# A change to a kernel

A Trainium2 kernel in raw Bass. Each change is traced through the code before it is run; then its result is given, and at the end why.

## The inputs

The reference program's inputs, by name, type and shape:

~~~text
x: float32 [64, 256, 256]
ctx_768: float32 [64, 77, 192]
L0_xattn_Wq: float32 [256, 512]
L0_xattn_Wk: float32 [192, 512]
L0_xattn_Wv: float32 [192, 512]
L0_xattn_Wo: float32 [512, 256]
L0_xattn_bo: float32 [256]
L0_ffn_sim_matrix: float32 [256, 16]
L0_ffn_gates: float32 [16]
L0_ffn_q_proj: float32 [16, 256, 64]
L0_ffn_k_proj: float32 [16, 256, 64]
L0_ffn_v_proj: float32 [16, 256, 64]
L0_ffn_o_proj: float32 [16, 64, 256]
~~~

## The kernel

This version passes the check below. Parts that the changes do not touch are left out, as marked.

~~~python
import concourse.bass as bass
from concourse import mybir
from concourse.alu_op_type import AluOpType as ALU
from contextlib import ExitStack
F32 = mybir.dt.float32
F32R = mybir.dt.float32r
U32 = mybir.dt.uint32
ACT = mybir.ActivationFunctionType
AX = mybir.AxisListType
def xattn_moe_kernel(nc, x, ctx_in, Wq, Wk, Wv, Wo, bo, sim_matrix, gates, q_proj, k_proj, v_proj, o_proj, out, rw_dram):
    B, T, C = x.shape
    NC, DC = ctx_in.shape[1:]
    P = 128
    NT = T // P
    CC = C // P
    INNER = Wq.shape[1]
    D = 64
    H = INNER // D
    HC = INNER // P
    GB = 3
    GROUPS = (B + GB - 1) // GB
    KEYS = GB * NC
    KP = KEYS + KEYS % 2
    TK = KP // 2
# ... lines 25 to 27 left out
    E = sim_matrix.shape[1]
    QKV = 3 * D
    EP = E // 2
# ... lines 31 to 33 left out
    SCALE = D ** -0.5
    MASKED = -1e30
    BIG = 3e38
# ... lines 37 to 48 left out
    assert len(A_ORDER) % A_BANKS == 0
    B_XT, B_QKV = 0, 2
    B_FILLS, B_BANKS = B_QKV + NT * EP, 3
    C_QK, C_S, C_PT, C_PV = 0, 1, 2, 3
    assert B_FILLS % B_BANKS == 0
    HB = H // 2
    def b_at(n, fill):
        return B_FILLS * n + fill + 1
# ... lines 57 to 63 stand in the diff
        return per_batch * n + which + 1
    def on(n):
        return 0 <= n < B
    def job(i, slot):
# ... lines 68 to 75 left out
    with es:
        def sb(name, shape, dt=F32):
            return es.enter_context(nc.sbuf_tensor(name, shape, dt))
        def split(name, shape):
            return sb(name + "_hi", shape, F32R), sb(name + "_lo", shape, F32R)
        def sem(name):
            return es.enter_context(nc.semaphore(name))
# ... lines 83 to 90 left out
        sig = sb("sig", [P, E])
# ... lines 92 to 94 left out
        iota = sb("iota", [P, E])
        xt = sb("xt", [P, NT, C])
        xb = sb("xb", [P, NT, C])
        probs = sb("probs", [P, NT, HN])
        xn = probs[:, :, :].rearrange("p t c -> p (t c)")[:, 0:NT * C].rearrange("p (t c) -> p t c", t=NT)
        x2_first = sb("x2_first", [P, NT, C])
        late_tiles = sb("late_tiles", [P, 2 * NT * C + T])
        x2_tiles = [x2_first, *[late_tiles[:, k * NT * C:(k + 1) * NT * C].rearrange("p (t c) -> p t c", t=NT) for k in range(2)]]
        aT2 = late_tiles[:, 2 * NT * C:]
        stats = [sb(f"stats{k}", [P, NT, 6]) for k in (1, 2)]
        mv = [sb(f"mv{k}", [P, NT, 2]) for k in (1, 2)]
# ... lines 106 to 111 stand in the diff
        both = sb("both", [P, 2, 2, KP], F32R)
        only = sb("only", [P, 2, 2, KP], F32R)
        draft = sb("draft", [P, 2, 4 * C], F32R)
        gq = sb("gq", [P, HC, CC, 2, 2 * NC], F32R)
# ... lines 116 to 122 left out
        rw_all = sb("rw_all", [P, EP, T])
        z = sb("z", [P, NT, E])
# ... lines 125 to 136 left out
        rw = sb("rw", [P, NT, E])
        acc = sb("acc", [P, NT, 2, QKV])
# ... lines 139 to 146 left out
        x2n = mix[:, 2:2 + NT, :]
# ... lines 148 to 159 left out
        def bank_b(fill):
            return banks_b[fill % B_BANKS]
# ... lines 162 to 164 left out
        xt_fill, xt_hi, xt_evac = sem("xt_fill"), sem("xt_hi"), sem("xt_evac")
        s_fill = sem("s_fill")
        pt_fill, pt_hi, pt_evac = sem("pt_fill"), sem("pt_hi"), sem("pt_evac")
        y_fill, y_evac = sem("y_fill"), sem("y_evac")
        ct_fill, ct_hi, ct_evac = sem("ct_fill"), sem("ct_hi"), sem("ct_evac")
        kv_fill, kv_hi, kv_evac = sem("kv_fill"), sem("kv_hi"), sem("kv_evac")
        g_fill, g_hi, g_evac = sem("g_fill"), sem("g_hi"), sem("g_evac")
        u_fill, u_hi, u_evac = sem("u_fill"), sem("u_hi"), sem("u_evac")
        g_in, u_in = sem("g_in"), sem("u_in")
        draft_out = [sem(f"draft_out{k}") for k in range(2)]
        wq_fill, wq_hi = sem("wq_fill"), sem("wq_hi")
        b_fill, b_hi, b_evac = sem("b_fill"), sem("b_hi"), sem("b_evac")
        rT_fill, y2_fill, y2_evac = sem("rT_fill"), sem("y2_fill"), sem("y2_evac")
        c_fill, c_hi, c_evac = sem("c_fill"), sem("c_hi"), sem("c_evac")
        x_in, ct_in, y_out = sem("x_in"), sem("ct_in"), sem("y_out")
        ln_stats = [sem(f"ln_stats{k}") for k in (1, 2)]
        ln_var = [sem(f"ln_var{k}") for k in (1, 2)]
        ln_pow = [sem(f"ln_pow{k}") for k in (1, 2)]
        ln_done = [sem(f"ln_done{k}") for k in (1, 2)]
        rn_step = sem("rn_step")
        xb_ready = sem("xb_ready")
        s_max_ready, p_exp, p_sum_ready, p_ready = sem("s_max_ready"), sem("p_exp"), sem("p_sum_ready"), sem("p_ready")
        top_ready, idx_ready = sem("top_ready"), sem("idx_ready")
        pool_step = sem("pool_step")
        g_ready, e_ready, w_ready, w_sum_ready = sem("g_ready"), sem("e_ready"), sem("w_ready"), sem("w_sum_ready")
        rw_ready, qkv_ready, v2_ready = sem("rw_ready"), sem("qkv_ready"), sem("v2_ready")
        rwT_ready, rwT_out, rw_all_in, aT2_ready = sem("rwT_ready"), sem("rwT_out"), sem("rw_all_in"), sem("aT2_ready")
        p2_exp, p2_sum_ready, p2_ready = sem("p2_exp"), sem("p2_sum_ready"), sem("p2_ready")
        mix_ready, mix_hi, mix_lo = sem("mix_ready"), sem("mix_hi"), sem("mix_lo")
# ... lines 194 to 199 stand in the diff
        sim_raw, sim_sq = [setup[:, P + k * CC * E:P + (k + 1) * CC * E].rearrange("p (a b) -> p a b", a=CC) for k in range(2)]
        sim_n, half_e, iota_i = [setup[:, P + (2 * CC + k) * E:P + (2 * CC + k + 1) * E] for k in range(3)]
        iota_i = iota_i.bitcast(mybir.dt.int32)
        g_dram = nc.dram_tensor("g_dram", (GROUPS, GB, P, HC * CC * 2 * 2 * NC), F32, kind="Internal").ap()
# ... lines 204 to 206 left out
        SP_COLS = EP * T // 2
        stage = [*[mix[:, k * EP // 2:(k + 1) * EP // 2, :].rearrange("p a b -> p (a b)") for k in range(2)],
                 late_tiles[:, 0:SP_COLS]]
        SLOTS = len(stage)
        E4 = E // 4
        def proj_piece(cc, quarter):
# ... lines 213 to 216 left out
            hi, lo = [t[:, cc, E + e0 * QKV:E + e1 * QKV] for t in wqkv]
# ... lines 218 to 228 left out
        def chunked_piece(dst, src, n):
            cols = n * src.shape[2]
            hi, lo = [t.rearrange("p a b -> p (a b)") for t in dst]
            return ([(lambda s: s[:, 0:cols].rearrange("p (a b) -> p a b", a=n), src)], hi,
                    [(lo, hi, slice(0, P), slice(0, cols))])
        def context_piece(dst, src):
            hi, lo = dst
            return ([(lambda s: s[:, 0:INNER], src[0:P, :]), (lambda s: s[0:D, INNER:2 * INNER], src[P:DC, :]),
                     (lambda s: s[D:P, INNER:2 * INNER], src[P:DC, :])], hi[:, :, :].rearrange("p a b -> p (a b)"),
                    [(lo[:, :], hi[:, 0, :], slice(0, P), slice(0, INNER)),
                     (hi[D:P, 1, :], hi[D:P, 1, :], slice(D, P), slice(INNER, 2 * INNER))])
        wo2_rows = o_proj.rearrange("(a e) d b -> (e d) a b", e=2)
        PIECES = [
# ... lines 242 to 246 left out
            *[chunked_piece([t[:, k * EP // 2:(k + 1) * EP // 2, :] for t in wo2],
                            wo2_rows[:, k * EP // 2:(k + 1) * EP // 2, :], EP // 2) for k in range(2)],
        ]
        W_K, W_Q, W_V, W_O, W_QKV, W_O2 = 0, 2, 3, 5, (7, 9, 11, 13), 15
        assert len(PIECES) == W_O2 + 1 and all(piece[1] is None or piece[1].shape[1] <= SP_COLS for piece in PIECES)
# ... lines 252 to 258 stand in the diff
            def load_x(n):
                if n:
                    sp.wait_ge(xb_ready, at(1, n - 1, 0))
                    sp.wait_ge(ln_done[0], at(NT, n - 1, NT - 1))
                sp.dma_start(xt[:, :, :], x[n, :, :].rearrange("(t p) c -> p t c", p=P)).then_inc(x_in, 16)
# ... lines 264 to 279 left out
            def store_u(gm, f):
                hc, slot = f // 2, f % 2
# ... lines 282 to 287 left out
            def load_g(n):
                gm, b = n // GB, n % GB
                for k in range(2):
                    sp.wait_ge(draft_out[k], stored(gm) + 16 * (H // 2))
                if n:
                    sp.wait_ge(s_fill, at(2 * NT, n - 1, 3))
                sp.dma_start(gq[:, :, :, :, :].rearrange("p a b c d -> p (a b c d)").bitcast(F32), g_dram[gm, b, :, :]).then_inc(g_in, 16)
            def load_u(n):
                gm, b = n // GB, n % GB
                for k in range(2):
                    sp.wait_ge(draft_out[k], stored(gm + 1))
                if n:
                    sp.wait_ge(y_fill, at(1, n - 1, 0))
                full = (PC - 1) * P
                sp.dma_start(uo[:, 0:PC - 1, :, :].rearrange("p a b c -> p a (b c)").bitcast(F32),
                             u_dram[gm, b, 0:full, :].rearrange("(a p) x -> p a x", p=P)).then_inc(u_in, 16)
                sp.dma_start(uo[0:REST, PC - 1, :, :].rearrange("p b c -> p (b c)").bitcast(F32),
                             u_dram[gm, b, full:HN, :]).then_inc(u_in, 16)
# ... lines 306 to 312 left out
            def load_weights(pieces):
                for k in pieces:
                    if k >= SLOTS:
                        sp.wait_ge(wt_ready, k - SLOTS + 1)
                    for view, src in PIECES[k][0]:
                        sp.dma_start(view(stage[k % SLOTS]), src).then_inc(wt_in[k % SLOTS], 16)
            load_weights(range(0, 1))
            load_x(0)
            load_weights(range(1, 4))
            load_ctx(1)
            load_weights(range(4, 6))
            def step(i):
                def turn(slot):
                    if job(i, slot):
# ... lines 327 to 329 left out
                        elif kind == "u":
                            store_u(gm, f)
                if i % 3 == 2 and i // 3 + 3 < GROUPS:
                    load_ctx(i // 3 + 3)
# ... lines 334 to 343 stand in the diff
                turn("E2")
                turn("E3")
                turn("M1")
                turn("M2")
                turn("M3")
                if i % 3 != 1 and on(i + 2):
                    load_u(i + 2)
                turn("L1")
                turn("L2")
            for hc, pieces in enumerate(((6,), (7, 8), (9,), (10, 11))):
# ... lines 354 to 363 stand in the diff
        @block.tensor
        def _(pe):
            def product(dst, lhs, rhs, start=True, stop=True):
                nc.tensor.matmul(dst, lhs[1], rhs[0], start=start, stop=False)
                nc.tensor.matmul(dst, lhs[0], rhs[1], start=False, stop=False)
                return nc.tensor.matmul(dst, lhs[0], rhs[0], start=False, stop=stop)
            def part(pair, *at_):
                return [t[at_] for t in pair]
            def freed(slot, i):
                for back in range(A_BANKS, 3 * len(A_ORDER), A_BANKS):
                    place = A_ORDER.index(slot) - back
                    held, at_step = A_ORDER[place % len(A_ORDER)], i + place // len(A_ORDER)
                    if held[:2] == "PT":
                        if on(at_step + 1):
# ... lines 378 to 387 left out
                    elif job(at_step, held):
                        return taken(*job(at_step, held))
                last = [opening for opening in OPENING if bank_job(0, *opening) is bank_a(slot)][-1]
                return taken(0, *last)
            def taken(gm, kind, f):
                if kind == "ct":
                    pe.wait_ge(ct_evac, at(1, gm, 0))
                elif kind == "k":
                    pe.wait_ge(kv_evac, at(H, gm, f))
                elif kind == "v":
                    pe.wait_ge(kv_evac, at(H, gm, HC + f))
                elif kind == "g":
                    pe.wait_ge(g_evac, at(H, gm, f))
                else:
# ... lines 402 to 408 stand in the diff
            def weights(n, piece):
                if n == 0:
                    pe.wait_ge(wt_ready, piece + 1)
            def a_xT(n):
                pe.wait_ge(ln_done[0], at(NT, n, NT - 1))
                for cc in range(CC):
                    for t in range(NT):
                        last = nc.tensor.transpose(bank_a("XT")[:, cc * T + t * P:cc * T + (t + 1) * P],
                                                   xn[:, t, cc * P:(cc + 1) * P], ident[:, :])
                last.then_inc(xt_fill, 1)
# ... lines 419 to 433 left out
            def j_k(gm, hc):
# ... lines 435 to 437 left out
                context_product(bank_job(gm, "k", hc)[:, keys], wk, slice(hc * P, (hc + 1) * P), keys).then_inc(kv_fill, 1)
            def j_v(gm, hc):
                weights(gm, W_V)
                keys = slice(0, KP)
                context_product(bank_job(gm, "v", hc)[:, keys], wv, slice(hc * P, (hc + 1) * P), keys).then_inc(kv_fill, 1)
            def j_g(gm, f):
                hc, cc = f // 2, f % 2
                weights(gm, W_Q)
                pe.wait_ge(kv_evac, at(H, gm, hc))
                keys = slice(0, KP)
                for e in range(2):
                    dst, w_ = bank_job(gm, "g", f)[:, e * KP:e * KP + keys.stop], wq[:, 2 * hc + e, cc * P:(cc + 1) * P]
# ... lines 450 to 452 left out
            def j_u(gm, f):
                hc, tile = f // 2, f % 2
                weights(gm, W_O)
                pe.wait_ge(kv_evac, at(H, gm, HC + hc))
                keys = slice(tile * TK, (tile + 1) * TK)
                for e in range(2):
                    dst, w_ = bank_job(gm, "u", f)[0:keys.stop - keys.start, e * C:(e + 1) * C], wo[:, 2 * hc + e, :]
# ... lines 460 to 462 left out
            def a_s(n, j):
# ... lines 464 to 472 left out
            def a_pT(n, k):
# ... lines 474 to 479 left out
                last.then_inc(pt_fill, 1)
            def a_y(n, t):
# ... lines 482 to 509 left out
            def b_qkv(n, j):
                fill, ep, t = B_QKV + j, j // NT, j % NT
# ... lines 512 to 517 left out
                lo = 0 if ep == 0 else E + 2 * ep * QKV
# ... lines 519 to 523 left out
            def c_qk(n):
# ... lines 525 to 530 left out
            def c_s(n):
                pe.wait_ge(rwT_ready, at(1, n, 0))
                pe.wait_ge(c_evac, c_read(n, C_QK))
                for t in range(NT):
                    keys, dst = (t + 1) * P, bank_c(C_S)[:, t * P:t * P + (t + 1) * P]
# ... lines 536 to 593 left out
            def step(i):
                nxt, ahead, now, before, earlier = [i + d for d in (2, 1, 0, -1, -2)]
                def do(n, fn, *k):
                    if on(n):
                        fn(n, *k)
                def fill(slot, n, fn, *k):
# ... lines 600 to 634 left out
                do(before, b_qkv, 12)
                fill("PT0", ahead, a_pT, 0)
                fill("PT1", ahead, a_pT, 1)
                do(before, b_qkv, 13)
                fill("PT2", ahead, a_pT, 2)
                do(before, b_qkv, 14)
                turn("E3")
                do(before, b_qkv, 15)
                do(now, b_xT, 0)
                do(now, b_xT, 1)
                turn("M1")
                fill("XT", nxt, a_xT)
                turn("M2")
                do(before, c_qk)
# ... lines 649 to 661 stand in the diff
                turn("L2")
            for i in range(-2, B + 2):
                step(i)
        @block.scalar
        def _(act):
            copy = ACT.Copy
            act.wait_ge(small_in, 48)
            nc.scalar.activation(half_e[:, :], sig[:, :], ACT.Exp, scale=-1.0).then_inc(sig_step, 1)
            def split_weights(k):
                hi = PIECES[k][1]
                act.wait_ge(wt_in[k % SLOTS], 16 * loads_before(k))
                nc.scalar.activation(hi, stage[k % SLOTS][:, 0:hi.shape[1]], copy).then_inc(wt_hi, 1)
            def query_weights():
                for k in range(HB):
                    act.wait_ge(wq_fill, k + 1)
                    nc.scalar.activation(wq[:, 2 * k:2 * k + 2, :].rearrange("p a b -> p (a b)"), (banks_b[1:3] + banks_c)[k][:, :], copy,
                                         scale=SCALE).then_inc(wq_hi, 1)
            def a_xT(n):
                act.wait_ge(xt_fill, at(1, n, 0))
                nc.scalar.activation(xT[0][:, :, :].rearrange("p a b -> p (a b)"), bank_a("XT")[:, :], copy).then_inc(xt_hi, 1)
            keys = slice(0, KEYS)
            def j_ct(gm):
# ... lines 684 to 689 left out
                nc.scalar.activation(cT[1][D:P, 1, keys], src[D:P, 1, keys], copy).then_inc(ct_hi, 1)
            def stacks(src, k, cols):
# ... lines 692 to 694 left out
                nc.scalar.activation(both[0:D, k, 1, cols], src[D:P, cols], copy).then_inc(kv_hi, 1)
            def j_k(gm, hc):
                act.wait_ge(kv_fill, at(H, gm, hc))
                if hc >= 2:
                    act.wait_ge(g_fill, at(H, gm, 2 * hc - 3))
                elif gm == 0:
                    act.wait_ge(pad_done, 4)
                else:
                    act.wait_ge(u_fill, at(H, gm - 1, 2 * hc + 5))
                stacks(bank_job(gm, "k", hc), hc % 2, keys)
            def j_v(gm, hc):
                act.wait_ge(kv_fill, at(H, gm, HC + hc))
                if hc < 2:
                    act.wait_ge(g_fill, at(H, gm, 2 * hc + 5))
                else:
                    act.wait_ge(u_fill, at(H, gm, 2 * hc - 3))
                stacks(bank_job(gm, "v", hc), hc % 2, keys)
            def j_g(gm, f):
# ... lines 713 to 717 left out
                dst = draft[:, slot, 0:GB * 4 * NC].rearrange("p (b l h k) -> p l h b k", b=GB, l=2, h=2)
                nc.scalar.activation(dst[:, 0], src.rearrange("p h (b k) -> p h b k", b=GB), copy).then_inc(g_hi, 1)
            def j_u(gm, f):
# ... lines 721 to 723 left out
                dst = draft[0:TK, slot, :].rearrange("p (h l c) -> p l h c", h=2, l=2)
                nc.scalar.activation(dst[:, 0], bank_job(gm, "u", f)[0:TK, :].rearrange("p (h c) -> p h c", h=2), copy).then_inc(u_hi, 1)
            def a_exp(n, j):
                half, t = j // 2, j % 2
                act.wait_ge(s_max_ready, at(2 * NT, n, j))
                for k in range(HB):
                    h = half * HB + k
                    last = nc.scalar.activation(probs[:, t, h * NC:(h + 1) * NC], bank_a(f"S{j}")[:, k * NC:(k + 1) * NC], ACT.Exp,
                                                bias=s_max[:, j, k:k + 1], accum_out=p_sum[:, half, 0, t, k:k + 1])
                last.then_inc(p_exp, 1)
            def a_pT(n, k):
                act.wait_ge(pt_fill, at(3, n, k))
                if k == 1:
                    nc.scalar.activation(pT[0][0:REST, PC - 1, :], bank_a("PT1")[0:REST, 0:T], copy).then_inc(pt_hi, 1)
                else:
                    t = k // 2
                    nc.scalar.activation(pT[0][:, 0:PC - 1, t * P:(t + 1) * P],
                                         bank_a(f"PT{k}")[:, :].rearrange("p (a b) -> p a b", a=PC - 1), copy).then_inc(pt_hi, 1)
            def b_xT(n, t):
                act.wait_ge(b_fill, b_at(n, B_XT + t))
                nc.scalar.activation(x2T[0][:, :, t * P:(t + 1) * P], bank_b(B_XT + t)[:, 0:CC * P].rearrange("p (a b) -> p a b", a=CC),
                                     copy).then_inc(b_hi, 1)
# ... lines 746 to 751 stand in the diff
            def c_qk(n):
                src = bank_c(C_QK)[:, 0:T]
                act.wait_ge(c_fill, c_at(n, C_QK))
                nc.scalar.activation(q_rows[0:D, :], src[0:D, :], copy)
                nc.scalar.activation(k_hi[D:P, :], src[D:P, :], copy)
                nc.scalar.activation(q_stack[D:P, :], src[0:D, :], copy)
                nc.scalar.activation(k_stack[0:D, :], src[D:P, :], copy).then_inc(c_hi, 1)
            def c_exp(n):
                for t in range(NT):
                    keys = slice(t * P, t * P + (t + 1) * P)
                    act.wait_ge(c_evac, c_read(n, C_S) - NT + 1 + t)
                    nc.scalar.activation(p2[:, keys], p2[:, keys], ACT.Exp, bias=m2[:, t:t + 1], scale=-1.0,
# ... lines 764 to 768 left out
            def c_rT(n):
                act.wait_ge(rT_fill, at(1, n, 0))
                if n:
                    act.wait_ge(mix_lo, at(4, n - 1, 0))
                nc.scalar.activation(rwT[:, :], bank_rT[0:E, 0:T], copy).then_inc(rwT_ready, 1)
# ... lines 774 to 782 left out
            def c_pv(n):
                act.wait_ge(c_fill, c_at(n, C_PV))
                nc.scalar.activation(aT2[:, :], bank_c(C_PV)[:, 0:T], copy).then_inc(aT2_ready, 1)
            def c_mix(n, j):
                act.wait_ge(mix_ready, at(4, n, j))
                nc.scalar.activation(mixs[0][:, 2 * j:2 * j + 2, :], mix[:, 2 * j:2 * j + 2, :], copy).then_inc(mix_hi, 1)
            split_weights(W_K)
            for kind, f in OPENING:
# ... lines 791 to 796 stand in the diff
                    j_v(0, f)
                elif kind == "g":
                    j_g(0, f)
                else:
                    j_u(0, f)
                for k in SPLIT_AFTER.get((kind, f), ()):
                    split_weights(k)
            def step(i):
                nxt, ahead, now, before, earlier = [i + d for d in (2, 1, 0, -1, -2)]
                def do(n, fn, *k):
                    if on(n):
                        fn(n, *k)
                def turn(slot):
                    if job(i, slot):
# ... lines 811 to 813 left out
                        elif kind == "k":
                            j_k(gm, f)
                        elif kind == "v":
                            j_v(gm, f)
                        elif kind == "g":
                            j_g(gm, f)
                        else:
# ... lines 821 to 847 stand in the diff
                do(before, c_mix, 2)
                turn("L1")
                do(before, c_mix, 3)
                turn("L2")
# ... lines 852 to 854 left out
        def _(dve):
# ... lines 856 to 864 left out
            def split_weights(k):
                dve.wait_ge(wt_hi, k + 1 if k < CC else k + 1 - CC)
                for lo, hi, rows, cols in PIECES[k][2]:
                    last = V.tensor_tensor(lo, stage[k % SLOTS][rows, cols], hi.bitcast(F32), ALU.subtract)
                last.then_inc(wt_ready, 1)
            def query_weights():
                for k in range(HB):
                    dve.wait_ge(wq_hi, k + 1)
                    for e, rows in enumerate((slice(D, P), slice(0, D))):
                        lo = wq[rows, 2 * k + e, :]
                        last = V.scalar_tensor_tensor(lo, (banks_b[1:3] + banks_c)[k][rows, e * C:(e + 1) * C], SCALE, lo.bitcast(F32),
                                                      ALU.mult, ALU.subtract)
                last.then_inc(wt_ready, 2)
            def ln_a(k, n, src):
                for t in range(NT):
                    V.bn_stats(stats[k][:, t, :], src[:, t, :]).then_inc(ln_stats[k], 1)
                for t in range(NT):
                    dve.wait_ge(ln_stats[k], at(2 * NT, n, t))
# ... lines 883 to 917 stand in the diff
                    V.tensor_scalar(rn[:, 1, :], rn[:, 0, :], TINY, None, ALU.max).then_inc(rn_step, 1)
                else:
                    dve.wait_ge(rn_step, at(3, n, 1))
# ... lines 921 to 923 left out
            def a_xT(n):
                hi, lo = flat(xT, slice(None), slice(None), slice(None))
                dve.wait_ge(xt_hi, at(1, n, 0))
                V.tensor_tensor(lo, bank_a("XT")[:, :], hi.bitcast(F32), ALU.subtract).then_inc(xt_evac, 1)
# ... lines 928 to 939 left out
            def j_k(gm, hc):
                dve.wait_ge(kv_hi, at(H, gm, hc))
                stacks(bank_job(gm, "k", hc), hc % 2, keys)
            def j_v(gm, hc):
                dve.wait_ge(kv_hi, at(H, gm, HC + hc))
                stacks(bank_job(gm, "v", hc), hc % 2, keys)
            def j_g(gm, f):
                dve.wait_ge(g_hi, at(H, gm, f))
                src = bank_job(gm, "g", f)[:, 0:2 * KP].rearrange("p (h x) -> p h x", h=2)[:, :, 0:KEYS]
                dst = draft[:, f % 2, 0:GB * 4 * NC].rearrange("p (b l h k) -> p l h b k", b=GB, l=2, h=2)
                V.tensor_tensor(dst[:, 1], src.rearrange("p h (b k) -> p h b k", b=GB), dst[:, 0].bitcast(F32),
                                ALU.subtract).then_inc(g_evac, 1)
            def j_u(gm, f):
                slot = f % 2
                dve.wait_ge(u_hi, at(H, gm, f))
                dst = draft[0:TK, slot, :].rearrange("p (h l c) -> p l h c", h=2, l=2)
                V.tensor_tensor(dst[:, 1], bank_job(gm, "u", f)[0:TK, :].rearrange("p (h c) -> p h c", h=2), dst[:, 0].bitcast(F32),
                                ALU.subtract).then_inc(u_evac, 1)
            def a_s(n, j):
# ... lines 959 to 961 left out
            def a_psum(n, half):
# ... lines 963 to 966 left out
            def a_pT(n, k):
                dve.wait_ge(pt_hi, at(3, n, k))
                if k == 1:
                    V.tensor_tensor(pT[1][0:REST, PC - 1, :], bank_a("PT1")[0:REST, 0:T], pT[0][0:REST, PC - 1, :].bitcast(F32),
                                    ALU.subtract).then_inc(pt_evac, 1)
                else:
                    cols = slice(k // 2 * P, (k // 2 + 1) * P)
                    V.tensor_tensor(pT[1][:, 0:PC - 1, cols], bank_a(f"PT{k}")[:, :].rearrange("p (a b) -> p a b", a=PC - 1),
                                    pT[0][:, 0:PC - 1, cols].bitcast(F32), ALU.subtract).then_inc(pt_evac, 1)
            def a_y(n):
                dve.wait_ge(y_fill, at(1, n, 0))
                dve.wait_ge(xb_ready, at(1, n, 0))
                V.tensor_tensor(x2_tiles[n % 3][:, :, :].rearrange("p a b -> p (a b)"), bank_a("Y")[:, :],
                                xb[:, :, :].rearrange("p a b -> p (a b)"), ALU.add).then_inc(y_evac, 1)
            def b_xT(n, t):
                dve.wait_ge(b_hi, at(NT, n, t))
                V.tensor_tensor(x2T[1][:, :, t * P:(t + 1) * P], bank_b(B_XT + t)[:, 0:CC * P].rearrange("p (a b) -> p a b", a=CC),
                                x2T[0].bitcast(F32)[:, :, t * P:(t + 1) * P], ALU.subtract).then_inc(b_evac, 1)
            def b_top(n):
                dve.wait_ge(rn_step, at(3, n, 2))
                for t in range(NT):
                    dve.wait_ge(b_fill, b_at(n, B_QKV + t))
                    V.scalar_tensor_tensor(z[:, t, :], bank_b(B_QKV + t)[:, 0:E], rn[:, 2, t:t + 1], sig[:, :],
                                           ALU.mult, ALU.subtract).then_inc(top_ready, 1)
# ... lines 991 to 994 left out
            def b_index(n):
# ... lines 996 to 1001 left out
            def b_wsum(n):
                dve.wait_ge(w_ready, at(1, n, 0))
                V.tensor_reduce(w_sum[:, 0, :], w[:, :, :], AX.X, ALU.add).then_inc(w_sum_ready, 1)
                dve.wait_ge(w_sum_ready, at(2, n, 0))
                V.reciprocal(w_sum[:, 1, :], w_sum[:, 0, :]).then_inc(w_sum_ready, 1)
# ... lines 1007 to 1026 stand in the diff
            def c_qk(n):
                dve.wait_ge(c_hi, at(2, n, 0))
                for stack, hi, rows in ((q_stack, q_rows, slice(0, D)), (k_stack, k_hi, slice(D, P))):
                    last = V.tensor_tensor(stack[rows, :], bank_c(C_QK)[rows, 0:T], hi.bitcast(F32)[rows, :], ALU.subtract)
                last.then_inc(c_evac, 1)
            def c_s(n):
                dve.wait_ge(c_fill, c_at(n, C_S))
                apart(dve)
                for t in range(NT):
                    keys = slice(t * P, t * P + (t + 1) * P)
                    V.tensor_tensor_reduce(out=p2[:, keys], in0=bank_c(C_S)[:, keys], in1=causal[:, T - (t + 1) * P:T],
                                           scale=-SCALE, scalar=BIG, op0=ALU.add, op1=ALU.min,
# ... lines 1039 to 1041 left out
            def c_p(n):
# ... lines 1043 to 1045 left out
                for t in range(NT):
                    keys = slice(t * P, t * P + (t + 1) * P)
                    V.tensor_scalar(p2[:, keys], p2[:, keys], p2_sum[:, 1, t:t + 1], None, ALU.mult).then_inc(p2_ready, 1)
            def c_mix(n, j):
# ... lines 1050 to 1053 left out
                V.tensor_tensor(mix[:, 2 * j:2 * j + 2, :], rw_all[:, 2 * j:2 * j + 2, :],
                                aT2[:, :].unsqueeze(1).to_broadcast([P, 2, T]), ALU.mult).then_inc(mix_ready, 1)
            def c_y(n):
                dve.wait_ge(y2_fill, at(1, n, 0))
                V.tensor_tensor(y[:, :, :].rearrange("p a b -> p (a b)"), bank_y2[:, :],
                                x2_tiles[n % 3][:, :, :].rearrange("p a b -> p (a b)"), ALU.add).then_inc(y2_evac, 1)
# ... lines 1060 to 1066 stand in the diff
                        gm, kind, f = job(i, slot)
                        if kind == "ct":
                            j_ct(gm)
                        elif kind == "k":
                            j_k(gm, f)
                        elif kind == "v":
                            j_v(gm, f)
                        elif kind == "g":
                            j_g(gm, f)
                        else:
                            j_u(gm, f)
# ... lines 1078 to 1133 stand in the diff
                turn("L2")
            dve.wait_ge(small_in, 48)
            V.tensor_tensor(sim_sq[:, :, :], sim_raw[:, :, :], sim_raw[:, :, :], ALU.mult).then_inc(sim_step, 1)
# ... lines 1137 to 1143 stand in the diff
            dve.wait_ge(sim_norm, 4)
            V.reciprocal(sim_n[:, :], sim_n[:, :]).then_inc(sim_step, 1)
            dve.wait_ge(sim_step, 2)
            V.tensor_tensor(sim_sq[:, :, :], sim_raw[:, :, :], sim_n[:, :].unsqueeze(1).to_broadcast([P, CC, E]),
                            ALU.mult).then_inc(sim_step, 1)
            dve.wait_ge(sim_step, 3)
            V.tensor_copy(wsim[0][:, :, :], sim_sq[:, :, :]).then_inc(sim_step, 1)
            dve.wait_ge(sim_step, 4)
            V.tensor_tensor(wsim[1][:, :, :], sim_sq[:, :, :], wsim[0].bitcast(F32)[:, :, :], ALU.subtract).then_inc(sim_step, 1)
            dve.wait_ge(sig_step, 1)
            V.tensor_scalar(half_e[:, :], half_e[:, :], 1.0, None, ALU.add).then_inc(sig_step, 1)
# ... lines 1155 to 1173 left out
        def _(pool):
            G = nc.gpsimd
            CHAIN = 9
            G.memset(ident[:, :], 0.0).then_inc(pool_step, 1)
            G.memset(causal[:, :], 0.0).then_inc(pool_step, 1)
            G.iota(iota_i[:, :], pattern=[[1, E]], base=0, channel_multiplier=0).then_inc(pool_step, 1)
            pool.wait_ge(pool_step, 3)
            G.affine_select(out=ident[:, :], in_=ident[:, :], compare_op=ALU.not_equal, fill=1.0, base=0,
                            pattern=[[-1, P]], channel_multiplier=1).then_inc(consts, 1)
            G.affine_select(out=causal[:, :], in_=causal[:, :], compare_op=ALU.is_ge, fill=MASKED, base=P,
                            pattern=[[-1, T]], channel_multiplier=1).then_inc(pool_step, 1)
            G.tensor_copy(iota[:, :], iota_i[:, :]).then_inc(pool_step, 1)
            pool.wait_ge(pool_step, 5)
            pool.wait_ge(consts, 4)
            START = 5
# ... lines 1189 to 1195 stand in the diff
                if n:
                    pool.wait_ge(ln_done[k], at(NT, n - 1, NT - 1))
# ... lines 1198 to 1203 stand in the diff
                    pool.wait_ge(small_in, 48)
                else:
                    pool.wait_ge(y_evac, at(1, n - 1, 0))
                G.tensor_tensor(xb[:, :, :], xt[:, :, :], bo_all[:, :].unsqueeze(1).to_broadcast([P, NT, C]),
                                ALU.add).then_inc(xb_ready, 1)
            def b_route_1(n):
                pool.wait_ge(top_ready, at(4, n, 3))
                apart(pool)
                G.tensor_scalar(z_top[:, :], top[:, :, 0], 0.0, None, ALU.max).then_inc(pool_step, 1)
                G.tensor_scalar(g[:, :, :], z[:, :, :], 0.0, None, ALU.max).then_inc(pool_step, 1)
                G.tensor_scalar(busy[:, :], top[:, :, 0], 0.0, 2.0 * E, ALU.is_gt, ALU.mult).then_inc(pool_step, 1)
                G.tensor_scalar(act_on[:, :, :], z[:, :, :], 0.0, None, ALU.is_gt).then_inc(pool_step, 1)
                pool.wait_ge(pool_step, chain(n, 1))
                G.tensor_tensor(g[:, :, :], g[:, :, :], z_top[:, :].unsqueeze(2).to_broadcast([P, NT, E]),
                                ALU.subtract).then_inc(g_ready, 1)
                pool.wait_ge(pool_step, chain(n, 2))
                G.tensor_tensor(wanted[:, :, :], iota[:, :].unsqueeze(1).to_broadcast([P, NT, E]),
                                busy[:, :].unsqueeze(2).to_broadcast([P, NT, E]), ALU.subtract).then_inc(pool_step, 1)
            def b_route_2(n):
                pool.wait_ge(idx_ready, at(3, n, 2))
                pool.wait_ge(pool_step, chain(n, 4))
                G.tensor_tensor(off[:, :, :, :], wanted[:, :, :].unsqueeze(2).to_broadcast([P, NT, 2, E]),
                                idxf[:, :, 0:2].unsqueeze(3).to_broadcast([P, NT, 2, E]), ALU.subtract).then_inc(pool_step, 1)
                pool.wait_ge(pool_step, chain(n, 5))
                G.tensor_scalar(picks[:, :, :, :], off[:, :, :, :], 0.0, None, ALU.is_equal).then_inc(pool_step, 1)
                for k in range(2):
                    pool.wait_ge(pool_step, chain(n, 6 + k))
                    G.tensor_tensor(act_on[:, :, :], act_on[:, :, :], picks[:, :, k, :], ALU.add).then_inc(pool_step, 1)
            def b_w(n):
                pool.wait_ge(pool_step, chain(n, 8))
                pool.wait_ge(e_ready, at(1, n, 0))
                G.tensor_tensor(w[:, :, :], w[:, :, :], act_on[:, :, :], ALU.mult).then_inc(w_ready, 1)
            def b_rw(n):
# ... lines 1237 to 1239 left out
                G.tensor_tensor(rw[:, :, :], w[:, :, :], w_sum[:, 1, :].unsqueeze(2).to_broadcast([P, NT, E]),
                                ALU.mult).then_inc(rw_ready, 1)
            def b_sum(n, t):
                pool.wait_ge(b_evac, b_read(n, B_QKV + NT * (EP - 1) + t))
# ... lines 1244 to 1247 left out
                G.tensor_tensor(qkv[:, t, :], acc[:, t, 0, :], acc[:, t, 1, :], ALU.add).then_inc(qkv_ready, 1)
            def c_v(n):
                pool.wait_ge(qkv_ready, at(NT, n, NT - 1))
# ... lines 1251 to 1254 left out
                G.tensor_copy(v2[0][:, :, :, :], v_in).then_inc(v2_ready, 1)
                pool.wait_ge(v2_ready, at(2, n, 0))
                G.tensor_tensor(v2[1][:, :, :, :], v_in, v2[0].bitcast(F32)[:, :, :, :], ALU.subtract).then_inc(v2_ready, 1)
            def a_p(n, half):
                pool.wait_ge(p_sum_ready, at(2, n, half))
                part = probs[:, :, half * HB * NC:(half + 1) * HB * NC].rearrange("p t (h k) -> p t h k", h=HB)
                G.tensor_tensor(part, part, p_sum[:, half, 1, :, :].unsqueeze(3).to_broadcast([P, NT, HB, NC]),
                                ALU.mult).then_inc(p_ready, 1)
            def c_mix(n, j):
                pool.wait_ge(mix_hi, at(4, n, j))
                G.tensor_tensor(mixs[1][:, 2 * j:2 * j + 2, :], mix[:, 2 * j:2 * j + 2, :],
                                mixs[0].bitcast(F32)[:, 2 * j:2 * j + 2, :], ALU.subtract).then_inc(mix_lo, 1)
            def step(i):
                nxt, ahead, now, before, earlier = [i + d for d in (2, 1, 0, -1, -2)]
                def do(n, fn, *k):
                    if on(n):
                        fn(n, *k)
# ... lines 1272 to 1311 left out
~~~

## The check

Each version is built for the chip and then run in the instruction-level simulator with its race detector on. The run must end, and the outputs must be finite and agree with the reference within bounds. A version can fail by a data race, a semaphore race, a deadlock, NaN or inf, wrong values, a read of memory that it has not written, or a refusal by the build. The simulator fills memory that was never written with NaN and refuses most reads of bytes that still belong to an earlier tile.

## Change 1, to the kernel above

~~~diff
--- before.py
+++ after.py
@@ -57,7 +57,8 @@
     def c_at(n, fill):
         return 4 * n + fill + 1
     def b_read(n, fill):
-        return (B_QKV + 2 * NT * EP) * n + (fill + 1 if fill < B_QKV else 2 * fill)
+        assert not B_QKV <= fill < B_QKV + NT
+        return (B_QKV + 2 * NT * (EP - 1)) * n + (fill + 1 if fill < B_QKV else 2 * (fill - NT))
     def c_read(n, fill):
         return 4 * n + (C_QK + 1, C_S + 2, C_PT + 2)[fill]
     def at(per_batch, n, which):
@@ -106,6 +107,8 @@
         pow_in = [sb(f"pow_in{k}", [P, 2, NT]) for k in (1, 2)]
         pow_out = [sb(f"pow_out{k}", [P, 2, NT]) for k in (1, 2)]
         rn = sb("rn", [P, 3, NT])
+        minus = [sb(f"minus{k}", [P, NT]) for k in (1, 2)]
+        shift = [sb(f"shift{k}", [P, NT]) for k in (1, 2)]
         ct = sb("ct", [TK, 2, 2 * P])
         xT = split("xT", [P, CC, T])
         cT = split("cT", [P, 2, KP])
@@ -194,6 +197,8 @@
         consts, wt_in, wt_hi, wt_ready = sem("consts"), [sem(f"wt_in{k}") for k in range(3)], sem("wt_hi"), sem("wt_ready")
         small_in, sig_step, sim_step, sim_norm = sem("small_in"), sem("sig_step"), sem("sim_step"), sem("sim_norm")
         pad_done = sem("pad_done")
+        acc_opened = sem("acc_opened")
+        ln_shift = [sem(f"ln_shift{k}") for k in (1, 2)]
         passed = sem("passed")
         setup = acc[:, :, :, :].rearrange("p a b c -> p (a b c)")
         ones = setup[:, 0:P]
@@ -252,7 +257,7 @@
         def loads_before(piece):
             return sum(len(PIECES[k][0]) for k in range(piece % SLOTS, piece + 1, SLOTS))
         SPLIT_AFTER = {("k", 1): (W_V,), ("k", 2): (W_O - 1, W_O), ("k", 3): (6,), ("v", 0): (7,), ("v", 1): (8,),
-                       ("u", 0): (9,), ("u", 2): (10,), ("u", 7): range(11, len(PIECES))}
+                       ("u", 0): (9,), ("u", 2): (10,)}
         block = es.enter_context(nc.Block())
         @block.sync
         def _(sp):
@@ -334,10 +339,14 @@
                 turn("E0")
                 if on(i + 2) and i + 2 > 0:
                     load_x(i + 2)
-                if on(i + 2):
+                if i == -1:
+                    load_weights((14,))
+                if on(i + 2) and i + 2 > 0:
                     load_g(i + 2)
+                if i == -1:
+                    load_weights((15,))
                 turn("E1")
-                if i % 3 == 2 and on(i + 1):
+                if i % 3 == 2 and on(i + 1) and i + 1 > 0:
                     load_u(i + 1)
                 if on(i - 2):
                     store(i - 2)
@@ -354,10 +363,12 @@
                 store_g(0, 2 * hc)
                 store_g(0, 2 * hc + 1)
                 load_weights(pieces)
-            for hc, pieces in enumerate(((12,), (13,), (), (14, 15))):
+            load_g(0)
+            for hc, pieces in enumerate(((12,), (13,), (), ())):
                 store_u(0, 2 * hc)
                 store_u(0, 2 * hc + 1)
                 load_weights(pieces)
+            load_u(0)
             for i in range(-2, B + 2):
                 step(i)
             sp.wait_ge(y_out, 16 * B)
@@ -402,7 +413,9 @@
                     pe.wait_ge(u_evac, at(H, gm, f))
             def ring_b(n, fill):
                 if n or fill >= B_BANKS:
-                    if fill >= B_BANKS:
+                    if B_QKV <= fill - B_BANKS < B_QKV + NT:
+                        pe.wait_ge(acc_opened, at(NT, n, fill - B_BANKS - B_QKV))
+                    elif fill >= B_BANKS:
                         pe.wait_ge(b_evac, b_read(n, fill - B_BANKS))
                     else:
                         pe.wait_ge(b_evac, b_read(n - 1, fill - B_BANKS + B_FILLS))
@@ -649,13 +662,13 @@
                 do(now, b_qkv, 0)
                 turn("M3")
                 do(now, b_qkv, 1)
+                do(now, b_qkv, 2)
                 do(before, c_s)
-                do(now, b_qkv, 2)
                 fill("Y", ahead, a_y, 0)
+                do(ahead, a_y, 1)
                 do(before, c_pT)
-                do(ahead, a_y, 1)
+                do(now, b_qkv, 3)
                 do(before, c_pv)
-                do(now, b_qkv, 3)
                 do(now, b_qkv, 4)
                 turn("L1")
                 do(now, b_qkv, 5)
@@ -746,6 +759,33 @@
             def b_exp(n):
                 act.wait_ge(g_ready, at(1, n, 0))
                 nc.scalar.activation(w[:, :, :], g[:, :, :], ACT.Exp).then_inc(e_ready, 1)
+            def b_first(n, t):
+                act.wait_ge(rw_ready, at(1, n, 0))
+                act.wait_ge(b_fill, b_at(n, B_QKV + t))
+                if n == 0:
+                    act.wait_ge(sim_step, 5)
+                else:
+                    act.wait_ge(qkv_ready, at(NT, n - 1, t))
+                for e in range(2):
+                    last = nc.scalar.activation(acc[:, t, e, :], bank_b(B_QKV + t)[:, E + e * QKV:E + (e + 1) * QKV], copy,
+                                                scale=rw[:, t, e:e + 1])
+                last.then_inc(acc_opened, 1)
+            def ln_b(k, n, src, dst):
+                act.wait_ge(ln_shift[k], at(1, n, 0))
+                for t in range(NT):
+                    nc.scalar.activation(dst[:, t, :], src[:, t, :], ACT.Identity, bias=shift[k][:, t:t + 1],
+                                         scale=pow_out[k][:, 0, t:t + 1]).then_inc(ln_done[k], 1)
+            def ln1_b(n):
+                if n:
+                    act.wait_ge(xt_fill, at(1, n - 1, 0))
+                    act.wait_ge(pt_fill, at(3, n - 1, 2))
+                ln_b(0, n, xt, xn)
+            def ln2_b(n):
+                if n:
+                    act.wait_ge(b_fill, b_at(n - 1, B_XT + 1))
+                if n > 1:
+                    act.wait_ge(mix_lo, at(4, n - 2, 1))
+                ln_b(1, n, x2_tiles[n % 3], x2n)
             def c_part(n, fill, dst, src):
                 act.wait_ge(c_fill, c_at(n, fill))
                 nc.scalar.activation(dst, src, copy).then_inc(c_hi, 1)
@@ -791,6 +831,7 @@
                 if kind == "ct":
                     j_ct(0)
                     query_weights()
+                    ln1_b(0)
                 elif kind == "k":
                     j_k(0, f)
                 elif kind == "v":
@@ -821,27 +862,42 @@
                             j_u(gm, f)
                 turn("E0")
                 do(before, c_rT)
+                if i == -1:
+                    split_weights(11)
                 do(ahead, a_exp, 0)
                 do(ahead, a_exp, 1)
                 do(ahead, a_exp, 2)
                 do(ahead, a_exp, 3)
+                if i == -1:
+                    split_weights(12)
+                do(now, ln2_b)
                 turn("E1")
                 turn("E2")
                 do(ahead, a_pT, 0)
                 do(ahead, a_pT, 1)
                 do(before, c_rw)
                 do(ahead, a_pT, 2)
+                if i == -1:
+                    split_weights(13)
+                if nxt:
+                    do(nxt, ln1_b)
                 turn("E3")
                 do(now, b_xT, 0)
                 do(now, b_xT, 1)
                 turn("M1")
                 do(nxt, a_xT)
+                if i == -1:
+                    split_weights(14)
+                do(before, c_qk)
                 turn("M2")
-                do(before, c_qk)
                 turn("M3")
+                if i == -1:
+                    split_weights(15)
                 do(before, c_exp)
                 do(now, b_exp)
+                do(now, b_first, 0)
                 do(before, c_pT)
+                do(now, b_first, 1)
                 do(before, c_pv)
                 do(before, c_mix, 0)
                 do(before, c_mix, 1)
@@ -883,35 +939,23 @@
                     apart(dve)
                     V.bn_aggr(mv[k][:, t, :], stats[k][:, t, :]).then_inc(ln_stats[k], 1)
                 dve.wait_ge(ln_stats[k], at(2 * NT, n, 2 * NT - 1))
+                if n:
+                    dve.wait_ge(ln_shift[k], at(1, n - 1, 0))
+                V.tensor_scalar(minus[k][:, :], mv[k][:, :, 0], -1.0, None, ALU.mult).then_inc(ln_var[k], 1)
                 if k == 0:
                     V.tensor_scalar(pow_in[k][:, 0, :], mv[k][:, :, 1], EPS, None, ALU.add).then_inc(ln_var[k], 1)
                 else:
                     V.tensor_scalar(pow_in[k][:, 0, :], mv[k][:, :, 1], EPS, None, ALU.add).then_inc(ln_var[k], 1)
                     V.tensor_scalar(pow_in[k][:, 1, :], mv[k][:, :, 1], float(C), None, ALU.mult).then_inc(ln_var[k], 1)
-            def ln_b(k, n, src, dst):
-                dve.wait_ge(ln_pow[k], at(1, n, 0))
-                for t in range(NT):
-                    V.tensor_scalar(dst[:, t, :], src[:, t, :], mv[k][:, t, 0:1], pow_out[k][:, 0, t:t + 1],
-                                    ALU.subtract, ALU.mult).then_inc(ln_done[k], 1)
             def ln1_a(n):
                 dve.wait_ge(x_in, 16 * (n + 1))
                 ln_a(0, n, xt)
-            def ln1_b(n):
-                if n:
-                    dve.wait_ge(xt_fill, at(1, n - 1, 0))
-                    dve.wait_ge(pt_fill, at(3, n - 1, 2))
-                ln_b(0, n, xt, xn)
             def ln2_a(n):
                 dve.wait_ge(y_evac, at(1, n, 0))
                 ln_a(1, n, x2_tiles[n % 3])
-            def ln2_b(n):
-                if n:
-                    dve.wait_ge(b_fill, b_at(n - 1, B_XT + 1))
-                if n > 1:
-                    dve.wait_ge(mix_lo, at(4, n - 2, 1))
-                ln_b(1, n, x2_tiles[n % 3], x2n)
             def b_norm(n, k):
                 if k == 0:
+                    dve.wait_ge(ln_pow[1], at(1, n, 0))
                     V.tensor_tensor(rn[:, 0, :], pow_out[1][:, 0, :], pow_out[1][:, 1, :], ALU.mult).then_inc(rn_step, 1)
                 elif k == 1:
                     dve.wait_ge(rn_step, at(3, n, 0))
@@ -1007,20 +1051,15 @@
             def b_qkv(n, j):
                 fill, ep, t = B_QKV + j, j // NT, j % NT
                 dve.wait_ge(b_fill, b_at(n, fill))
-                if j == 0:
-                    dve.wait_ge(rw_ready, at(1, n, 0))
-                if ep == 0 and n:
-                    dve.wait_ge(qkv_ready, at(NT, n - 1, t))
                 for k in range(2):
                     e = 2 * ep + k
-                    lo = (E if ep == 0 else 0) + k * QKV
-                    src = bank_b(fill)[:, lo:lo + QKV]
-                    if ep == 0:
-                        V.tensor_scalar(acc[:, t, k, :], src, rw[:, t, e:e + 1], None, ALU.mult).then_inc(b_evac, 1)
+                    src = bank_b(fill)[:, k * QKV:(k + 1) * QKV]
+                    if ep == 1:
+                        dve.wait_ge(acc_opened, at(NT, n, t))
                     else:
                         dve.wait_ge(b_evac, b_read(n, fill - NT) - 1 + k)
-                        V.scalar_tensor_tensor(acc[:, t, k, :], src, rw[:, t, e:e + 1], acc[:, t, k, :],
-                                               ALU.mult, ALU.add).then_inc(b_evac, 1)
+                    V.scalar_tensor_tensor(acc[:, t, k, :], src, rw[:, t, e:e + 1], acc[:, t, k, :],
+                                           ALU.mult, ALU.add).then_inc(b_evac, 1)
             def c_part(n, fill, which, pair, src):
                 dve.wait_ge(c_hi, at(2, n, which))
                 V.tensor_tensor(pair[1], src, pair[0].bitcast(F32), ALU.subtract).then_inc(c_evac, 1)
@@ -1060,7 +1099,7 @@
             def step(i):
                 nxt, ahead, now, before, earlier = [i + d for d in (2, 1, 0, -1, -2)]
                 def do(n, fn, *k):
-                    if on(n) and not (fn in (ln1_a, ln1_b) and n == 0):
+                    if on(n) and not (fn is ln1_a and n == 0):
                         fn(n, *k)
                 def turn(slot):
                     if job(i, slot):
@@ -1078,56 +1117,62 @@
                 do(before, b_qkv, 6)
                 turn("E0")
                 do(before, b_qkv, 7)
+                if i == -1:
+                    split_weights(11)
+                do(ahead, a_s, 0)
                 do(now, ln2_a)
-                do(ahead, a_s, 0)
                 do(before, b_qkv, 8)
                 do(ahead, a_s, 1)
-                do(now, ln2_b)
                 do(before, b_qkv, 9)
                 do(ahead, a_s, 2)
-                do(now, b_norm, 0)
                 do(before, b_qkv, 10)
-                do(now, b_norm, 1)
                 do(ahead, a_psum, 0)
                 do(ahead, a_s, 3)
+                do(now, b_norm, 0)
+                do(nxt, ln1_a)
+                do(now, b_norm, 1)
+                do(ahead, a_psum, 1)
                 do(now, b_norm, 2)
-                do(ahead, a_psum, 1)
                 do(before, b_qkv, 11)
+                if i == -1:
+                    split_weights(12)
                 turn("E1")
                 do(earlier, c_y)
+                do(before, b_qkv, 12)
                 turn("E2")
-                do(nxt, ln1_a)
-                do(before, b_qkv, 12)
                 do(ahead, a_pT, 0)
                 do(ahead, a_pT, 1)
                 do(before, b_qkv, 13)
                 do(ahead, a_pT, 2)
-                do(nxt, ln1_b)
+                if i == -1:
+                    split_weights(13)
                 do(before, b_qkv, 14)
+                do(before, b_qkv, 15)
                 turn("E3")
-                do(before, b_qkv, 15)
                 do(now, b_xT, 0)
                 do(now, b_xT, 1)
                 turn("M1")
                 do(nxt, a_xT)
+                if i == -1:
+                    split_weights(14)
+                do(before, c_qk)
                 turn("M2")
-                do(before, c_qk)
                 do(now, b_top)
+                do(now, b_index)
+                if i == -1:
+                    split_weights(15)
                 do(before, c_s)
-                do(now, b_index)
                 do(before, c_p)
                 turn("M3")
+                do(now, b_wsum)
+                do(ahead, a_y)
                 do(before, c_pT)
-                do(now, b_wsum)
-                do(now, b_qkv, 0)
-                do(now, b_qkv, 1)
-                do(ahead, a_y)
+                do(now, b_qkv, 2)
+                do(now, b_qkv, 3)
                 do(before, c_mix, 0)
-                do(now, b_qkv, 2)
                 do(before, c_mix, 1)
-                do(now, b_qkv, 3)
+                do(now, b_qkv, 4)
                 do(before, c_mix, 2)
-                do(now, b_qkv, 4)
                 do(before, c_mix, 3)
                 turn("L1")
                 do(now, b_qkv, 5)
@@ -1137,7 +1182,6 @@
             ln1_a(0)
             dve.wait_ge(sim_norm, 1)
             V.tensor_copy(sim_n[:, :], bank_b(0)[:, 0:E]).then_inc(sim_norm, 1)
-            ln1_b(0)
             split_weights(0)
             dve.wait_ge(sim_norm, 3)
             V.tensor_scalar(sim_n[:, :], sim_n[:, :], TINY, None, ALU.max).then_inc(sim_norm, 1)
@@ -1189,7 +1233,7 @@
             def chain(n, which):
                 return CHAIN * n + which + 1 + START
             def power(n, k):
-                pool.wait_ge(ln_var[k], at(k + 1, n, k))
+                pool.wait_ge(ln_var[k], at(k + 2, n, k + 1))
                 m = (k + 1) * NT
                 src = pow_in[k][:, :, :].rearrange("p a b -> p (a b)")[:, 0:m]
                 dst = pow_out[k][:, :, :].rearrange("p a b -> p (a b)")[:, 0:m]
@@ -1198,6 +1242,8 @@
                     if k == 1:
                         pool.wait_ge(rn_step, at(3, n - 1, 0))
                 G.tensor_tensor(dst, src, expo[:, 0:m], ALU.pow).then_inc(ln_pow[k], 1)
+                pool.wait_ge(ln_pow[k], at(1, n, 0))
+                G.tensor_tensor(shift[k][:, :], minus[k][:, :], pow_out[k][:, 0, :], ALU.mult).then_inc(ln_shift[k], 1)
             def a_xb(n):
                 pool.wait_ge(x_in, 16 * (n + 1))
                 if n == 0:
~~~

### Trace

1. Hunks in diff order.
   - `b_read`: b_evac count per batch changes.
   - SBUF `minus`, `shift`; semaphores `acc_opened`, `ln_shift`.
   - `SPLIT_AFTER`: pieces 11 to 15 leave the opening.
   - SP: pieces 14 and 15 load at i == -1; `load_g(0)` and `load_u(0)` move to the opening.
   - PE: `ring_b` waits `acc_opened` for two fills; `b_qkv`, `c_s`, `a_y`, `c_pT` reorder.
   - ACT gains `b_first`, `ln_b`, `ln1_b`, `ln2_b` and splits 11 to 15; `c_qk` precedes M2.
   - DVE loses `ln_b`, `ln1_b` and `ln2_b`, gains `minus`, and its step is reordered.
   - Pool: `power` waits on a larger `ln_var` and computes `shift`.

2. b_evac counts. Calls `b_qkv` up to 15 give NT*EP = 16, so with NT = 2, EP = 8, B_FILLS = 18. Increments per batch are 2 from `b_xT` plus 2 for each of 14 DVE fills, 30 in all; B_QKV + 2*NT*(EP-1) = 30. Fill 4 gives 2*(4-2) = 4, the value after its second increment. Fill 17 gives 30. For ep = 2, fill 6, `b_read(n, fill - NT) - 1 + k` is 3 then 4, matching fill 4's two writes. `b_sum` asks 28 and 30. The counts agree.

3. PSUM ring. Fill 5 reuses fill 2's bank and waits `at(NT, n, 0)` = 2n+1; fill 6 waits 2n+2. Fills 3 and 4 wait for the `b_xT` counts, and fills 0 to 2 wait for the previous batch's 15 to 17. Could DVE's `b_top` still be reading banks of fills 2 and 3? `b_first` waits `rw_ready`, which descends from `top_ready`, so those reads precede `acc_opened`. ACT and DVE work on different banks in the overlap, since fill 4 is bank 1 and fills 2 and 3 are banks 2 and 0.

4. `acc`. For n = 0 it overlays `setup`. `sim_step` 5 is the increment of the subtraction that last reads `sim_sq`. `half_e` and `iota_i` lie at columns 208 to 240, inside acc[:, 0, 1]. `half_e` feeds the DVE chain to `sig`, and `sig` is an input of `b_top`, before `rw_ready`; the tail of that chain is left out. `iota_i` was read by Pool before `wait_ge(pool_step, 5)`. For n > 0, `qkv_ready` at (n-1, t) covers Pool's reads. DVE's ep == 1 accumulation waits `acc_opened`, whose increment sits on the second ACT write; ACT is a strict FIFO. `rw` reaches DVE through the same chain.

5. Layer norm values. `ln_b` computes x*pow + (-mean*pow), the same quantity as (x - mean)*pow. `ln_var` now rises by 2 (k = 0) or 3 (k = 1) per batch, and `at(k + 2, n, k + 1)` gives 2n+2 or 3n+3. `shift` is computed after `wait_ge(ln_pow[k], ...)`, and its inputs are both written by then. Its rewrite waits `ln_done` of n-1, which also protects `pow_out` from ACT's reads. `minus` and `pow_in` are rewritten after `ln_shift` of n-1. `b_norm` 0 now has its own `ln_pow[1]` wait, which the removed DVE `ln_b` used to supply.

6. Operand legality. The Trainium skill (ScalarE activation page) has scale and bias as immediates or per-partition pointers, with PSUM or SBUF operands. `b_first` uses Copy with a pointer scale; that page says Copy gets special operand handling without saying what, so a small doubt about the builder remains. Pool's new `tensor_tensor` has only SBUF operands.

7. `xn` and `x2n`. `xn` overlays `probs`; `ln1_b(n)` waits `xt_fill` and `pt_fill` 2 of n-1 and sits after ACT's `a_pT(ahead, 2)`. `if nxt` skips n = 0, done in the opening. `load_x` waits `ln_done[0]`, now raised by ACT after the statistics that fed it. `x2n` is mix[:, 2:4]; for n > 1 `mix_lo` of (n-2, 1) is awaited. `c_mix(before, 1)` on DVE follows DVE's `b_xT(now)`, which descends from the PE read of `x2n`.

8. Staging. stage 0 is mix[:, 0:4], stage 2 is the late x2 tiles. Piece 15 uses slot 0. Can ACT overwrite it in `ln2_b(0)` at i = 0 before DVE has read it? `ln_shift[1]` descends from `ln2_a(0)` on DVE, after split 15 in step -1. Piece 14 uses slot 2; `a_y(1)` writes there only at i = 0, while `a_y(0)` writes `x2_first`. Slot reuse: load 14 waits `wt_ready` 12 (piece 11), load 15 waits 13 (piece 12). Splits run 11, 12, 13, 14, 15 on both engines.

9. Loads. `load_g(0)` formerly ran at i = -2 and `load_u(0)` at i = -1 under `i % 3 == 2`; both old places are now excluded, so each runs once. Their `draft_out` waits are met by stores issued before them. At i = -1, -1 % 3 = 2, so `load_u(1)` still runs.

10. Deadlock in step -1. SP reaches load 14 after `load_x(1)`; split 11 follows only E0 on ACT and DVE, and piece 11 is already loaded. `load_g(1)` needs `s_fill` 4, which PE gives from gq loaded in the opening. Load 15 needs split 12, after `a_exp` 3 on ACT. DVE's split 15 stands before DVE's M3, while ACT's stands after ACT's M3. If ACT's M3 holds a job in this step, it needs PE's M3 fill, whose bank and inputs come from earlier slots, which DVE has already served. No cycle follows in the printed lines.

11. Steady step. PE: b_qkv 0, 1, 2, c_s, a_y, c_pT, b_qkv 3, c_pv, b_qkv 4. ACT: c_exp, b_exp, b_first 0, c_pT, b_first 1, c_pv. DVE: c_s, c_p, M3, b_wsum, a_y, c_pT, b_qkv 2 and 3, c_mix. `b_first` 0 needs Pool's `rw`, after DVE's `b_wsum`, which needs `b_exp`. PE's b_qkv 3 needs `b_first` 0; c_pv needs DVE's c_pT, which needs ACT's c_pT. b_qkv 4 needs `b_first` 1, which precedes ACT's c_pv. The chain is acyclic.

12. DVE's `ln1_a(nxt)` now precedes `a_psum(ahead, 1)`. It needs `x_in`, and `load_x(nxt)` waits `xb_ready(ahead)`. Should Pool place `a_xb(ahead)` after `a_p(ahead, 1)` in the same step, a cycle would arise. Pool's step is left out; `a_xb(ahead)` can run once DVE's `a_y` of the previous step is done, so nothing printed forces the bad order. This stays open. ACT and DVE both take `c_qk` before M2, while PE fills M2 first; PE's M2 needs only slots already served.

13. Weighing: no fault is established. The riskiest new access is ACT's write of `acc` over `setup` and the previous batch, closed by `act.wait_ge(sim_step, 5)` and `qkv_ready`. The residual doubts are Pool's unseen order, which would give a hang, and Copy with a pointer scale, which would give a refusal. A pass is forecast.

Verdict before the run: it passes the check (chance of passing: 75 in 100).

### Result

The version passed the check. It also gave the right result on a Trainium2 chip.

## Why change 1 passed

A near version failed with a data race:

~~~text
RaceCondition: Single-core race (core 0)
READ(probs) without proper synchronization with prior op WRITE(probs) which is Activation instruction #68, but this READ is only synchronized with Activation instructions through #67.
Prior Instruction I-24000 : ACT Activation wait:S[ln_shift1]>=1 out=[dt.float32@probs_set:[[1232, 128], [1, 256]]] in=[dt.float32@xt_set:[[512, 128], [1, 256]], dt.float32@shift1_set:[[2, 128], [1, 1]], dt.float32@pow_out1_set:[[4, 128], [1, 1]], 0] func=ActivationFunctionType.Identity  update:S[ln_done1]++1
[cut]
~~~

From that version to this one:

~~~diff
--- before.py
+++ after.py
@@ -880,5 +880,6 @@
                 if i == -1:
                     split_weights(13)
-                do(nxt, ln1_b)
+                if nxt:
+                    do(nxt, ln1_b)
                 turn("E3")
                 do(now, b_xT, 0)
~~~

The move of layer norm 1 to ACT could most easily have broken in batch 0. The opening of ACT calls `ln1_b(0)` after `query_weights()`, and ACT's `step` at i = -2 has `nxt` = 0. The line `if nxt:` keeps the step from normalizing batch 0 a second time.

The near version had only `do(nxt, ln1_b)`, and ACT's `do` tests nothing but `on(n)`. For n = 0 the second call skips both waits under `if n:` and needs only `ln_shift[0]` at 1, which is already met. It rewrites `xn`, which lies in `probs`. PE's `a_xT(0)` waits for `ln_done[0]` at 2, and the opening call alone supplies that, so nothing orders PE's read with the rewrite.

The message fits: ACT #68 writes 256 columns of `probs` by `Identity` after `ln_shift1` at 1, while the read is ordered only through #67. The reader is not named; PE's transpose in `a_xT(0)` is likely, and #68 is likely the first write of the second call.

Before the change, DVE's `do` held the guard `not (fn in (ln1_a, ln1_b) and n == 0)`. The rule, that a consumer's count must cover the last write before its read where nothing else orders the two, comes from the code and the message.

The trace in hindsight. The forecast was right. Step 7 decided it: "`if nxt` skips n = 0, done in the opening" is the line that separates the two versions, though the step does not say what a second call would do, and step 13 ranks `acc` as the riskiest access instead.

The recounts agree: 30 `b_evac` increments per batch, `ln_var` at 2n+2 and 3n+3, and `wt_ready` at 12 and 13.

Steps 4 and 12 rested partly on left-out lines, the tail of the `sig` chain and Pool's step order. The pass settles the hang feared in step 12 for this check, and the build took the Copy with a pointer scale doubted in step 6; the chip also gave the right result.

To carry over. When a stage moves to another engine and its first batch is done in an opening, check that the skip of that batch moves into the new engine's step loop, because a repeated call rewrites the buffer after the count its reader waits for is already met.
